# A change to a kernel

A Trainium2 kernel in raw Bass. Each change is traced through the code before it is run; then its result is given, and at the end why.

## The inputs

The reference program's inputs, by name, type and shape:

~~~text
x: float32 [32, 64, 1024]
itok_B_0_15: int32 [32]
L0_cond_weights: float32 [16, 64, 64]
L0_ffn_w: float32 [1024, 1024]
L0_ffn_b: float32 [1024]
L1_cond_weights: float32 [16, 64, 64]
L1_ffn_q_weight: int32 [1024, 1024]
L1_ffn_q_scale: float32 [16384]
L1_ffn_bias: float32 [1024]
L1_ffn_lora_A: float32 [8, 1024]
L1_ffn_lora_B: float32 [1024, 8]
~~~

## The kernel

This version passes the check below. Parts that the changes do not touch are left out, as marked.

~~~python
from contextlib import ExitStack
import numpy as np
import concourse.bass as bass
from concourse import mybir
F32 = mybir.dt.float32
F32R = mybir.dt.float32r
I32 = mybir.dt.int32
I8 = mybir.dt.int8
ALU = mybir.AluOpType
ACT = mybir.ActivationFunctionType
P = 128
BANK = 512
# ... lines 13 to 25 left out
        for _ in range(200):
# ... lines 27 to 46 left out
def build(nc, x, itok, mix0, w0, b0, mix1, q_weight, q_scale, b1, lora_a, lora_b, out):
    B, C, T = x.shape
# ... lines 49 to 51 left out
    NT = B * C // P
    KB = T // P
    NH = T // BANK
    HB = KB // NH
    ND = KB * NH
# ... lines 57 to 60 left out
    SP = 3
    NM = 4
# ... lines 63 to 69 stand in the diff
    out_v = out.rearrange("(t s) c f -> t (s c) f", s=2)
    w0_v = w0.rearrange("(k p) o -> k p o", p=P)
    q_v = q_weight.rearrange("(h o p) (k i) -> h k p o i", h=NH, p=P, i=P)
    scale_v = q_scale.rearrange("(o p g) -> p o g", p=P, g=G)
    lora_b_v = lora_b.rearrange("(o p) r -> p o r", p=P)
# ... lines 75 to 104 stand in the diff
        def ps(name, shape):
            return ctx.enter_context(nc.psum_tensor(name, shape, F32))
        def sem(name):
            return ctx.enter_context(nc.semaphore(name))
        X = sb("X", [P, XS, T], F32)
        hh = sb("hh", [P, 2, KB, P], F32R)
        hl = sb("hl", [P, 2, KB, P], F32R)
        ys = sb("ys", [P, F, BANK], F32)
        col_scale = sb("col_scale", [P, T], F32)
        bias = sb("bias", [P, T], F32)
        mix = sb("mix", [P, NM, P], F32)
        loraA = sb("loraA", [P, T], F32R)
# ... lines 117 to 124 stand in the diff
        side_n = sb("side_n", [P, BANK], F32)
        b_raw = sb("b_raw", [P, KB, R], F32)
# ... lines 127 to 134 stand in the diff
        with ExitStack() as first_use:
            w_in = sb("w_in", [P, KB, T], F32, first_use)
            h23 = sb("h23", [P, 2, 2, KB, P], F32R, first_use)
            a_in = sb("a_in", [P, T], F32, first_use)
# ... lines 139 to 149 stand in the diff
            return hh[:, g % 2, :, :]
        def low(g):
            if g in (2, 3):
                return h23[:, 1, g - 2, :, :]
            return hl[:, g % 2, :, :]
        def x_of(g):
            if g < F:
                return x_first[:, g, :]
            return X[:, g % XS, :]
        def half(g, n):
            return x_of(g)[:, n * BANK:(n + 1) * BANK]
        def side(o, part):
            places = {A12: (0, 0), A11: (0, 1), S2: (1, 0), S3: (1, 1)}
# ... lines 163 to 170 stand in the diff
        acc = ps("acc", [P, F, BANK])
        spare = ps("spare", [P, 2, BANK])
        wT = acc[:, 3, :].rearrange("p (b c) -> p b c", b=HB)
        wT_flat = acc[:, 3, :]
# ... lines 175 to 181 stand in the diff
            return turned(g, h).rearrange("p b c -> p (b c)")
        def flat(h):
# ... lines 184 to 186 left out
        s_xin = [sem(f"s_xin{k}") for k in range(XS)]
        s_spill = [sem(f"s_spill{t}") for t in range(F)]
        s_left = [sem(f"s_left{k}") for k in range(XS)]
        s_win = [sem(f"s_win{i}") for i in range(NH * KB)]
# ... lines 191 to 200 left out
        s_xT = sem("s_xT")
        s_hh = sem("s_hh")
        s_hl = sem("s_hl")
        s_acc = sem("s_acc")
        s_ys = sem("s_ys")
        s_xb = sem("s_xb")
# ... lines 207 to 211 left out
        s_c21 = sem("s_c21")
# ... lines 213 to 229 left out
        s_line = sem("s_line")
        s_max = sem("s_max")
# ... lines 232 to 251 stand in the diff
            if g < F:
                eng.wait_ge(s_x0[g], 16)
# ... lines 254 to 261 stand in the diff
            return max(a for a in range(NTK) if TAKES[a][1] == tile and TAKES[a][2] is not None
                       and n in (None, TAKES[a][2]))
        block = ctx.enter_context(nc.Block())
        @block.sync
        def _(sp):
            def load_x(g):
                if g < F:
                    sp.dma_start(x_of(g), x_v[g]).then_inc(s_x0[g], 16)
                    return
                if g // XS > 1:
                    sp.wait_ge(s_left[g % XS], left_count(g - XS))
                src = out_v[g - NT] if g >= NT else x_v[g]
                sp.dma_start(x_of(g), src).then_inc(s_xin[g % XS], 16)
            def load_mix(g):
                need(sp, s_xT, NH * (g - NM + 1))
                table = mix1 if g >= NT else mix0
                for s in range(2):
                    c = sp.value_load(tok[0:1, 2 * (g % NT) + s:2 * (g % NT) + s + 1],
                                      min_val=0, max_val=NCOND - 1)
                    sp.dma_start(mix[s * C:(s + 1) * C, g % NM, s * C:(s + 1) * C],
                                 table[bass.ds(c, 1)].rearrange("a c d -> c (a d)")
                                 ).then_inc(s_mix[g % NM], 16)
            def load_q(d):
                k, n = PIECES[d]
                need(sp, s_qmid, d - 1)
                sp.dma_start(q_raw[:, d % 2, :, :], q_v[n, k]).then_inc(s_qin[d % 2], 16)
# ... lines 288 to 299 stand in the diff
            sp.dma_start(tok[:, :], itok.rearrange("(a b) -> a b", a=1)).then_inc(s_tok, 16)
            load_x(0)
            sp.wait_ge(s_tok, 16)
            sp.wait_ge(s_fill, 1)
            load_mix(0)
            load_x(1)
            load_mix(1)
            load_x(2)
            load_mix(2)
            load_x(3)
            load_mix(3)
            for k in range(KB):
                sp.dma_start(w_raw(k, 1), w0_v[k][:, BANK:T]).then_inc(s_win[KB + k], 16)
            sp.dma_start(bias[:, :], b0.rearrange("(a f) -> a f", a=1).to_broadcast([P, T])
                         ).then_inc(s_b0, 16)
            sp.wait_ge(s_fill, 4)
            for r in range(4):
                sp.dma_start(a_raw[32 * r:32 * r + R, :], lora_a).then_inc(s_ain, 16)
            load_q(0)
            load_q(1)
            sp.dma_start(scales[:, :, :], scale_v).then_inc(s_scales, 16)
# ... lines 321 to 328 left out
            for g in range(F, NT):
# ... lines 330 to 333 left out
                if g == F:
                    for t in range(F):
                        spill(t)
                else:
                    spill(g - 1)
                    load_x(g + 3)
# ... lines 340 to 357 stand in the diff
                store_half(NP - 1, tile, n)
            for t in range(F):
                sp.wait_ge(s_spill[t], 16)
            for k in range(XS):
                g = max(g for g in range(F, LAST + 1) if g % XS == k)
                sp.wait_ge(s_left[k], left_count(g))
        @block.gpsimd
        def _(pool):
            def add_bias(g):
                arrived(pool, g)
                pool.wait_ge(s_b1 if g >= NT else s_b0, 16)
                pool.wait_ge(s_xT, NH * (g + 1))
                pool.tensor_tensor(x_of(g), x_of(g), bias[:, :], ALU.add).then_inc(s_xb, 1)
            def result_half(q):
                t, n = q % F, q // F
                pool.wait_ge(s_xb, t + 1)
                pool.wait_ge(s_ys, q + 1)
                pool.tensor_tensor(half(t, n), half(t, n), ys[:, t, :], ALU.add).then_inc(s_res0, 1)
            def result(g):
                pool.wait_ge(s_xb, g + 1)
                pool.wait_ge(s_ys, NH * (g + 1))
                at = NH * g % F
                pool.tensor_tensor(x_of(g), x_of(g),
                                   ys[:, at:at + NH, :].rearrange("p a f -> p (a f)"), ALU.add
                                   ).then_inc(s_res0, NH)
            def sums(n, start, stop):
                cols = slice(n * BANK, (n + 1) * BANK)
                for j in range(start, stop):
                    pool.wait_ge(s_abs, n * KB + j + 1)
                    if j == 1:
                        pool.tensor_tensor(col_scale[:, cols], w_raw(ABS[0], n), w_raw(ABS[1], n),
                                           ALU.add).then_inc(s_sum, 1)
                    else:
                        pool.wait_ge(s_sum, n * (KB - 1) + j - 1)
                        pool.tensor_tensor(col_scale[:, cols], col_scale[:, cols],
                                           w_raw(ABS[j], n), ALU.add).then_inc(s_sum, 1)
            def weight(d):
# ... lines 395 to 397 left out
                pool.tensor_tensor(lev, lev, side_n[:, :], ALU.subtract).then_inc(s_lev, 1)
                pool.wait_ge(s_lev, d + 1)
                sc = scales[:, n * HB:(n + 1) * HB, 2 * k:2 * k + 2].unsqueeze(3).to_broadcast(
                    [P, HB, 2, P // 2])
                lev4 = lev.rearrange("p (o g i) -> p o g i", o=HB, g=2)
                pool.tensor_tensor(lev4, lev4, sc, ALU.mult).then_inc(s_wn, 1)
            def weights_of(m):
# ... lines 405 to 421 stand in the diff
                pool.tensor_tensor(side(o, 1).rearrange("p b c -> p (b c)"), plain(i),
                                   side(o, 0).rearrange("p b c -> p (b c)").bitcast(F32), ALU.subtract
# ... lines 424 to 432 stand in the diff
            pool.affine_select(out=ident[:, :], in_=ident[:, :], compare_op=ALU.not_equal, fill=1.0,
                               base=0, pattern=[[-1, P]], channel_multiplier=1).then_inc(s_ident, 1)
            sums(0, 1, KB)
            add_bias(0)
            sums(1, 1, 4)
            add_bias(1)
            sums(1, 4, KB)
# ... lines 440 to 444 left out
            pool.tensor_tensor(loraA[64:P, :], a_raw[64:P, :], loraA[64:P, :].bitcast(F32),
                               ALU.subtract).then_inc(s_al, 1)
# ... lines 447 to 452 left out
            add_bias(3)
# ... lines 454 to 458 left out
            weights_of(5)
            add_bias(F)
# ... lines 461 to 490 stand in the diff
        def _(act):
            def high_x(g, h):
                act.wait_ge(s_xT, NH * g + h + 1)
                if g >= F and h == 0:
                    act.wait_ge(s_acc, F + g - 3 if g < F + 2 else NH * (g - 1))
                act.activation(high(g)[:, h * HB:(h + 1) * HB, :], turned(g, h), ACT.Copy
                               ).then_inc(s_hh, 1)
            def signs(n, k):
# ... lines 499 to 502 left out
                act.wait_ge(s_sign, n * len(SIGNED) + SIGNED.index(k) + 1)
            def absolute(n, k):
                if k in BOTH:
                    act.wait_ge(s_T0, n * KB + k + 1)
# ... lines 507 to 511 left out
            def lines(start, stop):
                for u in range(start, stop):
                    d, number = divmod(u, 2 * NL + 1)
                    parity = d % 2
                    number -= 1
                    if number < 0:
                        act.wait_ge(s_qin[parity], 16 * (d // 2 + 1))
                        need(act, s_line, 2 * NL * (d - 1))
                        act.activation(q_mid[:, parity, :],
                                       q_raw[:, parity, :, :].rearrange("p o i -> p (o i)"), ACT.Copy,
                                       bias=-float(NF4_ZERO)).then_inc(s_qmid, 1)
                        continue
                    sign, j = divmod(number, NL)
                    slope, offset = (above, below)[sign][j]
                    if number == 0:
                        act.wait_ge(s_qmid, d + 1)
                    if j == 0 and sign == 0:
                        need(act, s_wT, d - SP + 1)
                        dst = side_p[:, d % SP, :]
                    elif j == 0:
                        need(act, s_lev, d)
                        dst = side_n[:, :]
                    else:
                        c = NC * sign + j - 1
                        need(act, s_max, 2 * NC * d + c - LR + 1)
                        if d == 0:
                            act.wait_ge(s_T0, NH * KB)
# ... lines 539 to 589 stand in the diff
                               ).then_inc(s_sideh, 1)
            def copy_product(p):
                act.wait_ge(s_prod, NPR * p + 2)
                if p == 0:
                    act.wait_ge(s_res0, NH * NT)
                else:
                    act.wait_ge(s_take, taken(p - 1, 2))
                act.activation(sum_of(2), acc[:, PRODUCTS[1][2], :], ACT.Copy).then_inc(s_p1, 1)
            def left_sides(p):
                high_A(p, A12, 1)
                high_A(p, A11, 0)
                copy_A21(p)
                for i in range(1, 5):
                    high_S(p, i)
                high_A(p, A22, 1)
            act.dma_start(b_raw[:, :, :], lora_b_v).then_inc(s_bin, 16)
            for k in range(KB):
                act.dma_start(w_raw(k, 0), w0_v[k][:, 0:BANK]).then_inc(s_win[k], 16)
# ... lines 608 to 641 left out
            absolute(1, 6)
# ... lines 643 to 649 stand in the diff
                    for h in range(NH):
                        act.wait_ge(s_bT, h + 1)
                        act.activation(loraB[:, h * BANK:(h + 1) * BANK], flat(h), ACT.Copy
                                       ).then_inc(s_loraB, 1)
# ... lines 654 to 666 stand in the diff
                if p + 1 < NP:
                    left_sides(p + 1)
        @block.vector
        def _(dve):
            def low_x(g, h):
                dve.wait_ge(s_hh, NH * g + h + 1)
                blocks = slice(h * HB, (h + 1) * HB)
                dve.tensor_tensor(low(g)[:, blocks, :], turned(g, h),
                                  high(g)[:, blocks, :].bitcast(F32), ALU.subtract
                                  ).then_inc(s_hl, 1)
            def ternary(n, k):
                i = n * KB + k
                if k in SIGNED:
                    dve.wait_ge(s_abs, n * KB + ABS.index(k) + 1)
                else:
                    dve.wait_ge(s_win[i], 16)
                    need(dve, s_T0, i - 1)
                    dve.tensor_scalar(spare[:, i % 2, :], w_raw(k, n), -THRESHOLD, None, ALU.is_le
                                      ).then_inc(s_neg, 1)
                    dve.wait_ge(s_neg, n * len(BOTH) + BOTH.index(k) + 1)
                dve.scalar_tensor_tensor(T0[:, n, k, :], w_raw(k, n), THRESHOLD, spare[:, i % 2, :],
                                         ALU.is_ge, ALU.mult if k in SIGNED else ALU.subtract
                                         ).then_inc(s_T0, 1)
# ... lines 690 to 695 stand in the diff
                                  col_scale[:, n * BANK:(n + 1) * BANK], ALU.mult).then_inc(s_ys, 1)
            def maxima(start, stop):
                for v in range(start, stop):
                    d, c = divmod(v, 2 * NC)
                    sign, j = divmod(c, NC)
                    dst = side_n[:, :] if sign else side_p[:, d % SP, :]
                    dve.wait_ge(s_line, 2 * NL * d + NL * sign + j + 2)
                    if j == 0:
                        ins = dve.scalar_tensor_tensor(dst, dst, 0.0, spare[:, c % LR, :],
                                                       ALU.max, ALU.max)
                    else:
# ... lines 707 to 747 stand in the diff
                    dve.wait_ge(s_c21, p + 1)
                    dve.wait_ge(s_xT, NH * (g + 2))
                    ins = dve.tensor_tensor(plain(1), turned_flat(g + 1, 1), plain(0), ALU.add)
                if i == 2:
                    dve.wait_ge(s_S, 4 * p + 1)
                    ins = dve.tensor_tensor(plain(2), plain(1), turned_flat(g, 0), ALU.subtract)
                if i == 3:
                    ins = dve.tensor_tensor(plain(3), turned_flat(g, 0), plain(0), ALU.subtract)
# ... lines 756 to 759 left out
            def take(p, a):
                i, tile, n = TAKES[a]
                dve.wait_ge(s_prod, NPR * p + i + 1)
                bank = acc[:, PRODUCTS[i][2], :]
                if i == 1:
                    dve.wait_ge(s_p1, p + 1)
                if n is None:
# ... lines 767 to 771 left out
                        dve.wait_ge(s_take, taken(p, 2))
# ... lines 773 to 786 stand in the diff
                dve.memset(where, value).then_inc(s_fill, 1)
# ... lines 788 to 795 left out
            for c in (32, 96):
                dve.tensor_tensor(b_wide[:, :, c:c + R], b_raw[:, :, :], b_wide[:, :, 0:R],
                                  ALU.subtract).then_inc(s_b4, 1)
# ... lines 799 to 816 left out
            leave_y(0)
            leave_y(1)
            for k in range(4, KB):
# ... lines 820 to 847 stand in the diff
                    take(p, a)
                    if p + 1 < NP and a == 5:
                        low_A(p + 1, A12, 1)
                        low_A(p + 1, A11, 0)
                    if p + 1 < NP and a == 6:
                        for i in range(1, 5):
                            sum_S(p + 1, i)
                if p + 1 < NP:
                    low_A(p + 1, A22, 1)
        @block.tensor
        def _(pe):
            def mixed(g):
                pe.wait_ge(s_mix[g % NM], 32 * (g // NM + 1))
                arrived(pe, g)
                if g == 2 or g == 3:
# ... lines 863 to 874 stand in the diff
                    mm = pe.matmul(turned(g, k // HB)[:, k % HB, :], x_of(g)[:, k * P:(k + 1) * P],
                                   mix[:, g % NM, :], start=True, stop=True)
                    if k % HB == HB - 1:
                        mm.then_inc(s_xT, 1)
            def first(g, n, h):
# ... lines 880 to 885 left out
                for k in range(h * HB, (h + 1) * HB):
                    pe.wait_ge(s_T0, n * KB + k + 1)
                    for j, a in enumerate((high(g), low(g))):
                        mm = pe.matmul(acc[:, bank_of(q), :], a[:, k, :], T0[:, n, k, :],
                                       start=(k == 0 and j == 0), stop=(k == KB - 1 and j == 1))
                if h == 1:
                    mm.then_inc(s_acc, 1)
            def main(g, n):
                q = NH * g + n
                bank_free(pe, q)
# ... lines 896 to 904 stand in the diff
                    pe.wait_ge(s_Al, 3 * p + {A12: 1, A11: 2, A22: 3}[o])
# ... lines 906 to 917 stand in the diff
                before = [k for k in had if k < i]
                if before:
# ... lines 920 to 930 stand in the diff
                left_ready(p, o)
                if p == 0:
                    right_ready(c)
                terms = [(side(o, 0), 0), (side(o, 1), 0), (side(o, 0), 1)]
                for k in range(HB):
                    for j, (a, part) in enumerate(terms):
                        mm = pe.matmul(acc[:, bank, :], a[:, k, :], w1(part, c, k),
                                       start=(k == 0 and j == 0),
                                       stop=(k == HB - 1 and j == len(terms) - 1))
                mm.then_inc(s_prod, 1)
            def column_sums(n):
                pe.wait_ge(s_sum, (n + 1) * (KB - 1))
# ... lines 943 to 946 left out
            def turn_b():
# ... lines 948 to 950 left out
                for o in range(KB):
                    mm = pe.transpose(xT[:, o // HB, o % HB, :], b_wide[:, o, :], ident[:, :])
                    if o % HB == HB - 1:
                        mm.then_inc(s_bT, 1)
            def turn_w(d):
# ... lines 956 to 963 stand in the diff
                pe.matmul(wT_flat, loraA[:, k * P:(k + 1) * P], loraB[:, n * BANK:(n + 1) * BANK],
                          start=False, stop=True).then_inc(s_wT, 1)
            mixed(0)
            mixed(1)
            first(0, 0, 0)
            mixed(2)
            first(1, 0, 0)
            mixed(3)
# ... lines 972 to 986 left out
            mixed(F)
# ... lines 988 to 1007 stand in the diff
    from concourse import mybir as _mybir
# ... lines 1009 to 1023 left out
~~~

## The check

Each version is built for the chip and then run in the instruction-level simulator with its race detector on. The run must end, and the outputs must be finite and agree with the reference within bounds. A version can fail by a data race, a semaphore race, a deadlock, NaN or inf, wrong values, a read of memory that it has not written, or a refusal by the build. The simulator fills memory that was never written with NaN and refuses most reads of bytes that still belong to an earlier tile.

## Change 1, to the kernel above

~~~diff
--- before.py
+++ after.py
@@ -63,7 +63,8 @@
     LAST = 2 * NT - 1
     F = 4
     XS = 4
-    NP = NT // 2
+    SB = NT + 4
+    NP = (2 * NT - SB) // 2
     assert C * 2 == P and NH == 2 and ND == NT and G == 16 and R == 8
     above, below = nf4_lines()
     x_v = x.rearrange("(t s) c f -> t (s c) f", s=2)
@@ -75,30 +76,36 @@
     BOTH = (2, 4, 6)
     SIGNED = tuple(k for k in range(KB) if k not in BOTH)
     ABS = (0, 1, 3, 2, 5, 4, 7, 6)
-    B11, B21, B22, T1, T2, T3, T4 = range(7)
+    B11, B21, B22, B12, T1, T2, T3, T4 = range(8)
     PIECES = [(j + HB * (r // 2), (0, 1, 1, 0)[r]) for j in range(HB) for r in range(4)]
-    ACT_READS, DVE_READS = (2, 1, 1, 1), (1, 1, 3, 2)
+    BLOCK = (B11, B12, B22, B21)
     A12, A11, S1, S2, S3, S4, A22 = range(7)
-    PRODUCTS = ((A12, B21, 0), (A11, B11, 3), (S1, T1, 1), (S2, T2, 2), (S3, T3, 0), (S4, B22, 3),
+    PRODUCTS = ((A12, B21, 3), (A11, B11, 0), (S1, T1, 1), (S2, T2, 2), (S3, T3, 3), (S4, B22, 0),
                 (A22, T4, 1))
     NPR = len(PRODUCTS)
     U, V = range(2)
     TAKES = ((0, 0, 0), (1, 0, 0), (3, U, None), (2, V, None), (4, 1, 0), (4, 1, 1), (5, 0, 1), (6, 1, 0))
     NTK = len(TAKES)
     SUMS = ((U, 1, 0), (V, 1, 1), (V, 0, 1))
-    W_ORDER = (T4, T2, B11, B21, B22, T1, T3)
-    def reads(counts, d):
-        return d // 4 * sum(counts) + sum(counts[:d % 4])
+    W_ORDER = (T1, T2, B11, B21, B22, T3, B12)
+    NTS = 12
+    COMPLETE = ((T1, 3), (T3, 5), (T2, 6), (T4, 10))
     def share(total, m):
         m = min(m, NH * NT - 3)
         whole = 3 * NH * F + 10 * (NH * (NT - F) - 3)
         return total * (3 * min(m, NH * F) + 10 * max(0, m - NH * F)) // whole
+    def sums_by(m):
+        return NTS * HB * (m - NH * NT) // (NH * (SB - NT))
     def ready_in(d):
         return next(m for m in range(NH * NT) if share(2 * NC * ND, m + 1) >= 2 * NC * (d + 1))
     def turned_in(d):
         return max(NH * F, ready_in(d) + 1)
     def bank_of(q):
+        if q >= NH * NT:
+            return (q + 3) % F
         return q % F if q < 2 * F else (q - 2 * F) % 3
+    def had_bank(q):
+        return max((p for p in range(q) if bank_of(p) == bank_of(q)), default=-1)
     with ExitStack() as ctx:
         def sb(name, shape, dt, until=ctx):
             return until.enter_context(nc.sbuf_tensor(name, shape, dt))
@@ -117,8 +124,7 @@
         loraB = sb("loraB", [P, T], F32R)
         scales = sb("scales", [P, KB, G], F32)
         ident = sb("ident", [P, P], F32)
-        sums_a = sb("sums_a", [P, BANK], F32)
-        sums_b = sb("sums_b", [P, BANK], F32)
+        ones = sb("ones", [P, P], F32)
         q_raw = sb("q_raw", [P, 2, HB, P], I32)
         q_mid = sb("q_mid", [P, 2, BANK], I8)
         side_p = sb("side_p", [P, SP, BANK], F32)
@@ -127,8 +133,9 @@
         tok = sb("tok", [1, B], I32)
         with ExitStack() as first_use:
             T0 = sb("T0", [P, NH, KB, BANK], F32R, first_use)
-        plain_sums = sb("plain_sums", [P, 5, BANK], F32)
-        sides = sb("sides", [P, NH * KB - 5, BANK], F32R)
+        W_T4 = sb("W_T4", [P, 2, HB, BANK], F32R)
+        side_S1 = sb("side_S1", [P, 2, BANK], F32R)
+        plain_sums = sb("plain_sums", [P, NH * KB - 2 * HB - 2, BANK], F32)
         with ExitStack() as first_use:
             x_first = sb("x_first", [P, F, T], F32, first_use)
         W01 = sb("W01", [P, NPR, 2, HB // 2, BANK], F32R)
@@ -139,11 +146,12 @@
             b_wide = sb("b_wide", [P, KB, P], F32, first_use)
         W23 = sb("W23", [P, NPR, 2, HB // 2, BANK], F32R)
         def w1(part, c, j):
+            if c == T4:
+                return W_T4[:, part, j, :]
             return (W01, W23)[j // 2][:, W_ORDER.index(c), part, j % 2, :]
         def w_raw(k, n):
             return w_in[:, k, n * BANK:(n + 1) * BANK]
         a_raw = a_in[:, :]
-        ones = sums_a[:, 0:P]
         def high(g):
             if g in (2, 3):
                 return h23[:, 0, g - 2, :, :]
@@ -163,8 +171,11 @@
             if o in places:
                 buf, h = places[o]
                 return (hh, hl)[part][:, buf, h * HB:(h + 1) * HB, :]
-            at = {S1: 1, S4: 3, A22: 5}[o]
-            return sides[:, at + part, :].rearrange("p (b c) -> p b c", b=HB)
+            if o == S1:
+                at = side_S1[:, part, :]
+            else:
+                at = w1(part, B12, {S4: 0, A22: 2}[o])
+            return at.rearrange("p (b c) -> p b c", b=HB)
         def plain(i):
             return plain_sums[:, i, :]
         xT = ps("xT", [P, NH, HB, P])
@@ -175,7 +186,7 @@
         def turned(g, h):
             if g in (1, 3):
                 return acc[:, 2 + h, :].rearrange("p (b c) -> p b c", b=HB)
-            if g >= NT and g % 2:
+            if g >= SB and g % 2:
                 return spare[:, h, :].rearrange("p (b c) -> p b c", b=HB)
             return xT[:, h, :, :]
         def turned_flat(g, h):
@@ -232,20 +243,24 @@
         s_lev = sem("s_lev")
         s_wn = sem("s_wn")
         s_wT = sem("s_wT")
-        s_wact = sem("s_wact")
-        s_wdve = sem("s_wdve")
+        s_Wh = sem("s_Wh")
+        s_Wl = sem("s_Wl")
+        s_res1 = sem("s_res1")
+        s_T = sem("s_T")
         s_Th = sem("s_Th")
-        s_Tl14 = sem("s_Tl14")
-        s_Tl32 = sem("s_Tl32")
         def need(eng, s, v):
             if v > 0:
                 eng.wait_ge(s, v)
         def bank_free(eng, q):
-            left = q - F if q < 3 * F - 1 else q - 3
-            if left >= 0:
+            left = had_bank(q)
+            if left >= NH * NT:
+                eng.wait_ge(s_res1, left - NH * NT + 1)
+            elif left >= 0:
                 eng.wait_ge(s_ys, left + 1)
         def tile_done(eng, t):
             eng.wait_ge(s_res0, F + t + 1 if t < F else NH * (t + 1))
+        def t_plain(c):
+            return plain({T1: 1, T3: 3, T2: 4, T4: 5}[c])
         def sum_of(i):
             return ys[:, i, :]
         def arrived(eng, g):
@@ -254,8 +269,7 @@
             else:
                 eng.wait_ge(s_xin[g % XS], 16 * (g // XS))
         def left_count(g):
-            stores = g // XS
-            return 16 * (stores + (1 if g >= NT + 2 * (NP - 1) else 0))
+            return 16 * (g // XS + (1 if g >= SB + 2 * (NP - 1) else 0))
         def taken(p, a):
             return NTK * p + a + 1
         def last_of(tile, n=None):
@@ -288,12 +302,15 @@
             def spill(t):
                 tile_done(sp, t)
                 sp.dma_start(out_v[t], x_of(t)).then_inc(s_spill[t] if t < F else s_left[t % XS], 16)
+            def store_one(g):
+                sp.wait_ge(s_res1, NH * (g - NT + 1))
+                sp.dma_start(out_v[g - NT], x_of(g)).then_inc(s_left[g % XS], 16)
             def store(p, tile):
-                g = NT + 2 * p + tile
+                g = SB + 2 * p + tile
                 sp.wait_ge(s_take, taken(p, last_of(tile)))
                 sp.dma_start(out_v[g - NT], x_of(g)).then_inc(s_left[g % XS], 16)
             def store_half(p, tile, n):
-                g = NT + 2 * p + tile
+                g = SB + 2 * p + tile
                 sp.wait_ge(s_take, taken(p, last_of(tile, n)))
                 sp.dma_start(out_v[g - NT][:, n * BANK:(n + 1) * BANK], half(g, n)
                              ).then_inc(s_left[g % XS], 16)
@@ -340,18 +357,26 @@
             sp.wait_ge(s_xb, NT)
             sp.dma_start(bias[:, :], b1.rearrange("(a f) -> a f", a=1).to_broadcast([P, T])
                          ).then_inc(s_b1, 16)
-            load_mix(NT + 3)
-            spill(NT - 1)
-            load_x(NT + 3)
+            for g in range(NT, SB):
+                load_mix(g + 3)
+                if g == NT:
+                    spill(NT - 1)
+                else:
+                    store_one(g - 1)
+                load_x(g + 3)
+            load_mix(SB + 3)
             for p in range(NP):
-                if p + 2 < NP:
-                    load_mix(NT + 2 * p + 4)
-                    load_mix(NT + 2 * p + 5)
-                if p > 0:
+                if p == 0:
+                    store_one(SB - 1)
+                    load_x(SB + 3)
+                else:
+                    if p + 1 < NP:
+                        load_mix(SB + 2 * p + 2)
+                        load_mix(SB + 2 * p + 3)
                     store(p - 1, 1)
                     if p + 1 < NP:
-                        load_x(NT + 2 * p + 2)
-                        load_x(NT + 2 * p + 3)
+                        load_x(SB + 2 * p + 2)
+                        load_x(SB + 2 * p + 3)
                 if p + 1 < NP:
                     store(p, 0)
             for tile, n in ((0, 0), (1, 1), (0, 1), (1, 0)):
@@ -405,17 +430,6 @@
                 for d in range(ND):
                     if ready_in(d) == m:
                         weight(d)
-            def low_sums_of(m):
-                for d in range(ND):
-                    if turned_in(d) == m - 1 and d % 4 in (1, 3):
-                        j, last = d // 4, d % 4 == 3
-                        pool.wait_ge(s_Th, 4 * j + (4 if last else 1))
-                        if d == 3:
-                            pool.wait_ge(s_spill[0], 16)
-                            pool.wait_ge(s_spill[1], 16)
-                        c = T4 if last else T1
-                        pool.tensor_tensor(w1(1, c, j), sums_a[:, :], w1(0, c, j).bitcast(F32),
-                                           ALU.subtract).then_inc(s_Tl14, 1)
             def low_side(p, i):
                 o = (S1, S2, S3, S4)[i - 1]
                 pool.wait_ge(s_sideh, NPR * p + o + 1)
@@ -424,9 +438,9 @@
                                    ).then_inc(s_Sl, 1)
             def add_sum(p, i):
                 which, tile, n = SUMS[i]
-                pool.wait_ge(s_xb, NT + 2 * p + tile + 1)
+                pool.wait_ge(s_xb, SB + 2 * p + tile + 1)
                 pool.wait_ge(s_take, taken(p, 2 + which))
-                t = half(NT + 2 * p + tile, n)
+                t = half(SB + 2 * p + tile, n)
                 pool.tensor_tensor(t, t, sum_of(which), ALU.add).then_inc(s_sum2, 1)
             pool.memset(ident[:, :], 0.0).then_inc(s_zero, 1)
             pool.wait_ge(s_zero, 1)
@@ -461,30 +475,27 @@
             weights_of(6)
             result_half(F + 2)
             weights_of(7)
-            for g in range(F, NT):
+            for g in range(F, SB):
                 if g == F:
                     result_half(F + 3)
-                else:
+                elif g <= NT:
                     result(g - 1)
                 weights_of(NH * g)
-                low_sums_of(NH * g)
                 add_bias(g + 1)
                 weights_of(NH * g + 1)
-                low_sums_of(NH * g + 1)
             low_side(0, 1)
-            result(NT - 1)
             low_side(0, 2)
-            add_bias(NT + 1)
+            add_bias(SB + 1)
             low_side(0, 3)
             low_side(0, 4)
             for p in range(NP):
                 for i in range(len(SUMS)):
                     add_sum(p, i)
                 if p + 1 < NP:
-                    add_bias(NT + 2 * p + 2)
+                    add_bias(SB + 2 * p + 2)
                     low_side(p + 1, 1)
                     low_side(p + 1, 2)
-                    add_bias(NT + 2 * p + 3)
+                    add_bias(SB + 2 * p + 3)
                     low_side(p + 1, 3)
                     low_side(p + 1, 4)
         @block.scalar
@@ -539,51 +550,41 @@
                         dst = spare[:, c % LR, :]
                     act.activation(dst, q_mid[:, parity, :], ACT.Copy, scale=slope, bias=offset
                                    ).then_inc(s_line, 1)
-            def piece(d):
-                j, r = divmod(d, 4)
+            def high_w(d):
                 act.wait_ge(s_wT, d + 1)
                 if d == 0:
                     act.wait_ge(s_acc, NH * F)
-                if r != 1:
-                    act.activation(w1(0, (B11, None, B22, B21)[r], j), wT_flat, ACT.Copy
-                                   ).then_inc(s_wact, 1)
-                if r == 0:
-                    need(act, s_Tl14, 2 * j)
-                    act.activation(sums_a[:, :], wT_flat, ACT.Copy).then_inc(s_wact, 1)
-                if r == 1:
-                    need(act, s_Tl32, 2 * j)
-                    act.activation(sums_b[:, :], wT_flat, ACT.Copy).then_inc(s_wact, 1)
-            def high_sums(d):
-                j, r = divmod(d, 4)
-                todo = {1: ((2, T1, sums_a),), 2: ((4, T3, sums_b), (5, T2, sums_a)),
-                        3: ((7, T4, sums_a),)}
-                for i, c, src in todo.get(r, ()):
-                    act.wait_ge(s_wdve, sum(DVE_READS) * j + i)
-                    if j == 0 and c == T2:
-                        act.wait_ge(s_spill[2], 16)
-                    if j == 0 and c == T4:
-                        act.wait_ge(s_spill[0], 16)
-                    act.activation(w1(0, c, j), src[:, :], ACT.Copy).then_inc(s_Th, 1)
+                act.activation(w1(0, BLOCK[d % 4], d // 4), wT_flat, ACT.Copy).then_inc(s_Wh, 1)
+            def high_sums(start, stop):
+                for u in range(start, stop):
+                    j, step = divmod(u, NTS)
+                    for c, at in COMPLETE:
+                        if step + 1 == at:
+                            act.wait_ge(s_T, u + 1)
+                            if u + 1 == COMPLETE[0][1]:
+                                for t in range(F):
+                                    act.wait_ge(s_spill[t], 16)
+                            act.activation(w1(0, c, j), t_plain(c), ACT.Copy).then_inc(s_Th, 1)
             def high_A(p, o, h):
-                g = NT + 2 * p + (o == A22)
+                g = SB + 2 * p + (o == A22)
                 act.wait_ge(s_xT, NH * g + h + 1)
                 if p == 0:
-                    act.wait_ge(s_acc, NH * NT if o == A22 else NH * (NT - 1))
+                    act.wait_ge(s_acc, NH * SB if o == A22 else NH * (SB - 1))
                 else:
                     act.wait_ge(s_prod, NPR * (p - 1) + o + 1)
                 act.activation(side(o, 0), turned(g, h), ACT.Copy).then_inc(s_sideh, 1)
             def copy_A21(p):
-                act.wait_ge(s_xT, NH * (NT + 2 * p + 1) + 1)
+                act.wait_ge(s_xT, NH * (SB + 2 * p + 1) + 1)
                 if p == 0:
-                    act.wait_ge(s_acc, NH * NT - 1)
+                    act.wait_ge(s_T, NTS * HB)
                 else:
                     act.wait_ge(s_S, 4 * p)
-                act.activation(plain(0), turned_flat(NT + 2 * p + 1, 0), ACT.Copy).then_inc(s_c21, 1)
+                act.activation(plain(0), turned_flat(SB + 2 * p + 1, 0), ACT.Copy).then_inc(s_c21, 1)
             def high_S(p, i):
                 o = (S1, S2, S3, S4)[i - 1]
                 act.wait_ge(s_S, 4 * p + i)
                 if p == 0:
-                    act.wait_ge(s_acc, NH * NT - 1 if o == S1 else NH * NT)
+                    act.wait_ge(s_acc, NH * SB)
                 else:
                     act.wait_ge(s_prod, NPR * (p - 1) + o + 1)
                 act.activation(side(o, 0).rearrange("p b c -> p (b c)"), plain(i), ACT.Copy
@@ -643,7 +644,7 @@
             act.wait_ge(s_ain, 64)
             act.activation(loraA[:, :], a_raw, ACT.Copy).then_inc(s_ah, 1)
             per = (2 * NL + 1) * ND
-            for g in range(NT):
+            for g in range(SB):
                 if g == 1:
                     colscale(1)
                 if g == 2:
@@ -654,13 +655,13 @@
                 for m in (NH * g, NH * g + 1):
                     for d in range(ND):
                         if turned_in(d) == m - 1:
-                            piece(d)
-                    if F - 1 <= g < NT - 1:
+                            high_w(d)
+                    if F - 1 <= g < SB - 1:
                         high_x(g + 1, m % NH)
-                    lines(share(per, m), share(per, m + 1))
-                    for d in range(ND):
-                        if turned_in(d) == m - 1:
-                            high_sums(d)
+                    if g < NT:
+                        lines(share(per, m), share(per, m + 1))
+                    else:
+                        high_sums(sums_by(m), sums_by(m + 1))
             left_sides(0)
             for p in range(NP):
                 copy_product(p)
@@ -690,6 +691,12 @@
             def leave_y(q):
                 n = q // F if q < 2 * F else q % NH
                 dve.wait_ge(s_acc, q + 1)
+                if q >= NH * NT:
+                    g = q // NH
+                    dve.wait_ge(s_xb, g + 1)
+                    dve.tensor_tensor(half(g, n), half(g, n), acc[:, bank_of(q), :], ALU.add
+                                      ).then_inc(s_res1, 1)
+                    return
                 dve.wait_ge(s_colscale, n + 1)
                 need(dve, s_res0, q - F + 1)
                 dve.tensor_tensor(ys[:, q % F, :], acc[:, bank_of(q), :],
@@ -707,41 +714,56 @@
                         dve.wait_ge(s_max, v)
                         ins = dve.tensor_tensor(dst, dst, spare[:, c % LR, :], ALU.max)
                     ins.then_inc(s_max, 1)
-            def piece(d):
-                j, r = divmod(d, 4)
-                dve.wait_ge(s_wact, reads(ACT_READS, d + 1))
-                if r != 1:
-                    c = (B11, None, B22, B21)[r]
-                    dve.tensor_tensor(w1(1, c, j), wT_flat, w1(0, c, j).bitcast(F32),
-                                      ALU.subtract).then_inc(s_wdve, 1)
-                if r == 1:
-                    dve.tensor_tensor(sums_a[:, :], wT_flat, sums_a[:, :], ALU.subtract
-                                      ).then_inc(s_wdve, 1)
-                if r == 2:
-                    dve.tensor_tensor(sums_b[:, :], wT_flat, sums_b[:, :], ALU.subtract
-                                      ).then_inc(s_wdve, 1)
-                    dve.wait_ge(s_Tl14, 2 * j + 1)
-                    dve.tensor_tensor(sums_a[:, :], wT_flat, sums_a[:, :], ALU.subtract
-                                      ).then_inc(s_wdve, 1)
-                if r == 3:
-                    dve.wait_ge(s_Tl32, 2 * j + 2)
-                    dve.tensor_tensor(sums_a[:, :], wT_flat, sums_a[:, :], ALU.subtract
-                                      ).then_inc(s_wdve, 1)
-            def low_sums(d):
-                j = d // 4
-                for i, c, src in ((2, T3, sums_b), (3, T2, sums_a)):
-                    dve.wait_ge(s_Th, 4 * j + i)
-                    if j == 0 and c == T2:
-                        dve.wait_ge(s_spill[3], 16)
-                    dve.tensor_tensor(w1(1, c, j), src[:, :], w1(0, c, j).bitcast(F32),
-                                      ALU.subtract).then_inc(s_Tl32, 1)
+            def low_w(d):
+                at = (BLOCK[d % 4], d // 4)
+                dve.wait_ge(s_Wh, d + 1)
+                dve.tensor_tensor(w1(1, *at), wT_flat, w1(0, *at).bitcast(F32), ALU.subtract
+                                  ).then_inc(s_Wl, 1)
+            def sums_of_blocks(start, stop):
+                for u in range(start, stop):
+                    j, step = divmod(u, NTS)
+                    def block(c, part):
+                        return w1(part, c, j).bitcast(F32)
+                    def combine(out, a, b, op, after):
+                        dve.wait_ge(s_T, NTS * j + after) if j or after else None
+                        dve.tensor_tensor(out, a, b, op).then_inc(s_T, 1)
+                    def low_part(c):
+                        dve.wait_ge(s_Th, 4 * j + 1 + [i for i, _ in COMPLETE].index(c))
+                        dve.tensor_tensor(w1(1, c, j), t_plain(c), block(c, 0), ALU.subtract
+                                          ).then_inc(s_T, 1)
+                    if step == 0:
+                        dve.wait_ge(s_Wl, 4 * (j + 1))
+                        dve.wait_ge(s_acc, NH * NT)
+                        combine(plain(0), block(B12, 0), block(B12, 1), ALU.add, 0)
+                    elif step == 1:
+                        combine(plain(1), plain(0), block(B11, 0), ALU.subtract, 1)
+                    elif step == 2:
+                        combine(plain(1), plain(1), block(B11, 1), ALU.subtract, 2)
+                    elif step == 3:
+                        combine(plain(2), block(B22, 0), block(B22, 1), ALU.add, 0)
+                    elif step == 4:
+                        combine(plain(3), plain(2), plain(0), ALU.subtract, 4)
+                    elif step == 5:
+                        combine(plain(4), plain(2), plain(1), ALU.subtract, 4)
+                    elif step == 6:
+                        low_part(T1)
+                    elif step == 7:
+                        combine(plain(5), block(B21, 0), plain(4), ALU.subtract, 6)
+                    elif step == 8:
+                        low_part(T3)
+                    elif step == 9:
+                        combine(plain(5), plain(5), block(B21, 1), ALU.add, 8)
+                    elif step == 10:
+                        low_part(T2)
+                    else:
+                        low_part(T4)
             def low_A(p, o, h):
-                g = NT + 2 * p + (o == A22)
+                g = SB + 2 * p + (o == A22)
                 dve.wait_ge(s_sideh, NPR * p + o + 1)
                 dve.tensor_tensor(side(o, 1), turned(g, h), side(o, 0).bitcast(F32), ALU.subtract
                                   ).then_inc(s_Al, 1)
             def sum_S(p, i):
-                g = NT + 2 * p
+                g = SB + 2 * p
                 if p > 0:
                     dve.wait_ge(s_Sl, 4 * (p - 1) + i)
                 if i == 1:
@@ -773,14 +795,14 @@
                     dve.tensor_tensor(sum_of(tile), bank, sum_of(2 if tile == U else U), ALU.add
                                       ).then_inc(s_take, 1)
                     return
-                dve.wait_ge(s_xb, NT + 2 * p + tile + 1)
+                dve.wait_ge(s_xb, SB + 2 * p + tile + 1)
                 earlier = [b for b in range(a) if TAKES[b][1:] == (tile, n)]
                 if earlier:
                     dve.wait_ge(s_take, taken(p, earlier[-1]))
                 summed = [b for b in range(len(SUMS)) if SUMS[b][1:] == (tile, n)]
                 if summed:
                     dve.wait_ge(s_sum2, len(SUMS) * p + summed[0] + 1)
-                t = half(NT + 2 * p + tile, n)
+                t = half(SB + 2 * p + tile, n)
                 dve.tensor_tensor(t, t, bank, ALU.add).then_inc(s_take, 1)
             for where, value in ((mix[:, :, :], 0.0), (b_wide[:, :, :], 0.0), (ones[:, :], 1.0),
                                  (a_raw, 0.0)):
@@ -820,28 +842,28 @@
                 ternary(1, k)
             leave_y(2)
             per = 2 * NC * ND
-            for g in range(NT):
+            for g in range(SB):
                 for m in (NH * g, NH * g + 1):
                     if g >= F:
                         leave_y(m - 1)
                     for d in range(ND):
                         if turned_in(d) == m - 1:
-                            piece(d)
-                    if F - 1 <= g < NT - 1:
+                            low_w(d)
+                    if F - 1 <= g < SB - 1:
                         low_x(g + 1, m % NH)
-                    elif m == NH * NT - 2:
+                    elif m == NH * SB - 2:
                         low_A(0, A12, 1)
                         low_A(0, A11, 0)
-                    elif m == NH * NT - 1:
+                    if g < NT:
+                        maxima(share(per, m), share(per, m + 1))
+                    else:
+                        sums_of_blocks(sums_by(m), sums_by(m + 1))
+                    if m == NH * SB - 1:
                         for i in range(1, 5):
                             sum_S(0, i)
-                    maxima(share(per, m), share(per, m + 1))
-                    for d in range(ND):
-                        if turned_in(d) == m - 1 and d % 4 == 2:
-                            low_sums(d)
                     if g < F and m % NH == 0:
                         leave_y(F - 1 + g)
-            leave_y(NH * NT - 1)
+            leave_y(NH * SB - 1)
             low_A(0, A22, 1)
             for p in range(NP):
                 for a in range(NTK):
@@ -863,12 +885,12 @@
                     pe.wait_ge(s_hl, NH * (g - 1))
                 elif g == F:
                     pe.wait_ge(s_loraB, NH)
-                elif F < g <= NT:
+                elif F < g <= SB:
                     pe.wait_ge(s_hl, NH * g)
-                elif g == NT + 1:
+                elif g == SB + 1:
                     pe.wait_ge(s_max, 2 * NC * ND)
-                elif g > NT + 1:
-                    p = (g - NT) // 2 - 1
+                elif g > SB + 1:
+                    p = (g - SB) // 2 - 1
                     pe.wait_ge(s_S, 4 * (p + 1))
                     pe.wait_ge(s_Al, 3 * p + (3 if g % 2 else 2))
                 for k in range(KB):
@@ -896,9 +918,18 @@
                 if n == 0:
                     pe.wait_ge(s_hl, NH * (g + 1))
                 for k in range(KB):
-                    for j, a in enumerate((high(g), low(g))):
-                        mm = pe.matmul(acc[:, bank_of(q), :], a[:, k, :], T0[:, n, k, :],
-                                       start=(k == 0 and j == 0), stop=(k == KB - 1 and j == 1))
+                    if g < NT:
+                        terms = [(high(g), T0[:, n, k, :]), (low(g), T0[:, n, k, :])]
+                    else:
+                        if g == NT:
+                            pe.wait_ge(s_Wl, PIECES.index((k, n)) + 1)
+                        c = ((B11, B12), (B21, B22))[k // HB][n]
+                        wh, wl = w1(0, c, k % HB), w1(1, c, k % HB)
+                        terms = [(high(g), wh), (low(g), wh), (high(g), wl)]
+                    for j, (a, b) in enumerate(terms):
+                        mm = pe.matmul(acc[:, bank_of(q), :], a[:, k, :], b,
+                                       start=(k == 0 and j == 0),
+                                       stop=(k == KB - 1 and j == len(terms) - 1))
                 mm.then_inc(s_acc, 1)
             def left_ready(p, o):
                 if o in (A12, A11, A22):
@@ -906,12 +937,8 @@
                 else:
                     pe.wait_ge(s_Sl, 4 * p + {S1: 1, S2: 2, S3: 3, S4: 4}[o])
             def right_ready(c):
-                if c in (B11, B21, B22):
-                    pe.wait_ge(s_wdve, reads(DVE_READS, ND))
-                elif c in (T1, T4):
-                    pe.wait_ge(s_Tl14, 2 * HB - (c == T1))
-                else:
-                    pe.wait_ge(s_Tl32, 2 * HB - (c == T3))
+                if c in (T1, T2, T3, T4):
+                    pe.wait_ge(s_T, NTS * (HB - 1) + {T1: 7, T3: 9, T2: 11, T4: 12}[c])
             def bank_left(p, i):
                 bank = PRODUCTS[i][2]
                 had = [k for k in range(NPR) if PRODUCTS[k][2] == bank]
@@ -920,11 +947,9 @@
                     pe.wait_ge(s_take, taken(p, max(a for a in range(NTK) if TAKES[a][0] == before[-1])))
                 elif p > 0:
                     pe.wait_ge(s_take, taken(p - 1, max(a for a in range(NTK) if TAKES[a][0] == had[-1])))
-                elif bank == F - 1:
-                    pe.wait_ge(s_wact, reads(ACT_READS, ND))
-                    pe.wait_ge(s_wdve, reads(DVE_READS, ND))
                 else:
-                    pe.wait_ge(s_ys, NH * NT - 2 + bank)
+                    q = max(q for q in range(NH * SB) if bank_of(q) == bank)
+                    pe.wait_ge(s_res1, q - NH * NT + 1)
             def product(p, i):
                 o, c, bank = PRODUCTS[i]
                 bank_left(p, i)
@@ -956,8 +981,7 @@
                 k, n = PIECES[d]
                 pe.wait_ge(s_wn, d + 1)
                 pe.wait_ge(s_ys, NH * F)
-                need(pe, s_wact, reads(ACT_READS, d))
-                need(pe, s_wdve, reads(DVE_READS, d))
+                need(pe, s_Wl, d)
                 for j in range(HB):
                     pe.matmul(wT[:, j, :], side_p[:, d % SP, j * P:(j + 1) * P], ident[:, :],
                               is_transpose=True, start=(j == 0), stop=False)
@@ -988,20 +1012,20 @@
             first(3, 1, 0)
             first(3, 1, 1)
             pe.wait_ge(s_al, 1)
-            for g in range(F, NT):
+            for g in range(F, SB):
                 mixed(g + 1)
                 for n in range(NH):
                     main(g, n)
                     for d in range(ND):
                         if turned_in(d) == NH * g + n:
                             turn_w(d)
-                    if g == NT - 1 and n == 0:
-                        mixed(NT + 1)
+                    if g == SB - 1 and n == 0:
+                        mixed(SB + 1)
             for p in range(NP):
                 for i in range(NPR):
                     product(p, i)
                     if p + 1 < NP and i in (4, 5):
-                        mixed(NT + 2 * p + i - 2)
+                        mixed(SB + 2 * p + i - 2)
 def kernel(**inputs):
     import numpy as _np
     import concourse.bacc as _bacc
~~~

### Trace

1. Hunks, in order.
- Constants: `SB = NT + 4`, `NP`, block and product tables, `W_ORDER`, `NTS`, `COMPLETE`, `sums_by`, `bank_of`, `had_bank`. These set acc banks and the tile split.
- Buffers: `sums_a`/`sums_b` go, `ones` gets its own space. `W_T4`, `side_S1` and a 6-row `plain_sums` replace `plain_sums`/`sides`.
- `w1`, `side`, `turned`: T4 lives in `W_T4`, S4/A22 in B12 slots, and odd tiles use spare only from SB.
- Semaphores: `s_Wh`, `s_Wl`, `s_res1`, `s_T` replace `s_wact`, `s_wdve`, `s_Tl14`, `s_Tl32`. `bank_free` and `left_count` are rewritten.
- Sync: `store_one`, and load/store loops for tiles NT to SB-1.
- Pool: `low_sums_of` removed, loop extended to SB.
- ACT: `high_w` and `high_sums` replace `piece`; the waits in `high_A`, `copy_A21`, `high_S` change; loop to SB.
- DVE: `leave_y` second branch, `low_w`, `sums_of_blocks`, loop to SB.
- PE: `main` with three terms, `right_ready`, `bank_left`, `turn_w` waits, loop to SB.

2. Constants. `assert ... NH == 2 and ND == NT` with NH = T // 512 gives T = 1024, KB = 8, HB = 4, ND = NT = 16. So SB = 20, NP = 6, LAST = 31. `sums_by(m)` = 48*(m-32)//8 = 6*(m-32): 0 at m = 32, 36 at 38, 42 at 39, 48 at 40.

3. Space. T0 is 2*8*2 KiB = 32 KiB per partition; `W_T4` 16 + `side_S1` 4 + `plain_sums` 12 = 32 KiB. The separate buffers shrink by 4 KiB and grow by 512 B. This closes.

4. Aliasing. Is T0 still read when its bytes are rewritten? The first writer is DVE step 0, after `dve.wait_ge(s_acc, NH * NT)`, and ACT's T4 copy follows `s_T`. T1 and T2 are entries 0 and 1 of W01, 8 KiB each, exactly over `x_first` (16 KiB). ACT waits for all four `s_spill[t]` at u = 2, before its first T copy, and DVE's low part follows `s_Th`. Both close.

5. Weight pieces. PIECES for j gives (j,0), (j,1), (4+j,1), (4+j,0), which matches `BLOCK = (B11, B12, B22, B21)` and the choice of `c` in `main`. The share reaches its total at m = 29, so `ready_in(15)` is 28 and `turned_in(15)` is 29; DVE runs `low_w(15)` at m = 30.

6. Bank 3. `bank_of(32)` = 35 % 4 = 3, which is also `wT`. `had_bank(32)` = 7, so `bank_free` waits only `s_ys` 8, and the first weight wait is `s_Wl` 1. Can the start matmul overwrite piece 15 while it is being read? `main(16, 0)` also waits `s_hl` >= 34. The increments to 33 and 34 come from `low_x(16, ...)`, queued on DVE after `low_w(15)` at m = 30. The Trainium skill's PSUM page calls the VectorE queue strict FIFO, but it also warns that instructions with no wait between them need care. No separate wait on `s_Wl` 16 stands before this matmul, so the cover rests on DVE finishing in queue order. That leaves a small doubt, not a found race.

7. Other banks. q = 33 to 35 wait for the exits of 29, 30, 31; q = 36 waits `s_res1` 1. In `bank_left` for p = 0, banks 3, 0, 1, 2 were last held by q = 36, 37, 38, 39, so the waits are `s_res1` 5, 6, 7, 8. These close.

8. Sync. Trips g = 16 to 19 load mixes 19 to 22, spill 15 then store 16 to 18, and load x 19 to 22. Then mix 23, `store_one(19)`, x 23. Trip p = 1 loads 24 and 25; p = 4 loads 30 and 31. `left_count(20)` = 80 is the count of tiles 4, 8, 12, 16, 20 on slot 0. Balanced.

9. Sum algebra at j = 0: plain(1) = B12 - B11 = T1 at `s_T` 3; plain(3) = B22 - B12 = T3 at 5; plain(4) = B22 - T1 = T2 at 6; plain(5) = B21 - T2 = T4 at 10. The old code formed the same four. `low_part` waits `s_Th` 4j+1 to 4j+4 in the same order as COMPLETE. Values close.

10. Mutual progress of ACT and DVE on `s_T`/`s_Th`, first trip. At m = 32 DVE runs u = 0 to 5 without needing `s_Th`; ACT waits 3, 5, 6. At m = 33 DVE runs u = 6 to 11, ACT waits 10, and DVE's last step waits `s_Th` 4. No cycle. The middle trips 34/35 and 36/37 repeat this. After m = 37 `s_T` can stand at 36.

11. Last trips, m = 38 and 39 (g = 19). Does the DVE still reach its sums? Here `F - 1 <= g < SB - 1` is false, so the branch `elif m == NH * SB - 2:` is taken at m = 38. It issues `low_A(0, A12, 1)`, and only afterwards does `sums_of_blocks(sums_by(m), sums_by(m + 1))` run, for u = 36 to 41. `low_A` begins with `dve.wait_ge(s_sideh, NPR * p + o + 1)`, that is `s_sideh` >= 1.

12. Who raises `s_sideh`? Only `high_A` and `high_S` on ACT. Their first call is in `left_sides(0)`, which stands after the whole `for g in range(SB)` loop. Before that ACT must finish `high_sums(36, 42)` at m = 38 and `high_sums(42, 48)` at m = 39. At u = 38 (j = 3, step 2) it meets `act.wait_ge(s_T, u + 1)`, that is `s_T` >= 39.

13. `s_T` is raised only by `combine` and `low_part` in `sums_of_blocks`, on DVE. Those for u = 36 and up sit behind `low_A` in DVE's queue. So DVE waits for `s_sideh` 1 with `s_T` at 36, while ACT waits for `s_T` 39 with `s_sideh` at 0. Neither queue can pass its wait, and no other engine increments either semaphore. The old order was harmless because the ACT `lines` work was all handed out by m = 28, leaving nothing in the last trips that depended on DVE's later work.

14. Remaining places. `high_A` for A12 waits `s_acc` 38, so tile 18's buffer 0 is free; S2/S3 wait 40. S4 and A22 in the B12 slots follow `s_T` 48 through `copy_A21` and `s_acc` 40. `copy_product` reads bank 0, where product 1 now lands, and DVE's take of that bank follows `s_p1`. These would close if reached. Lines 943 to 946, which use `ones`, are left out.

15. Weighing. The bank 3 reuse of step 6 rests on DVE order and is only a possible doubt. The wait cycle of steps 11 to 13 is present on every schedule: DVE stops at `low_A(0, A12, 1)` in m = 38 and ACT at u = 38 of `high_sums`. The forecast is a hang, before any Strassen product is started.

Verdict before the run: it deadlocks (chance of passing: 3 in 100).

### Result

The version deadlocked.

~~~text
DeadlockException: Deadlock detected!
simulate(): machine quiescent with 37 timeline(s) still parked — deadlock:
  core 0 I-1419: parked on SemWait { wait: SyncWait { sync_type: semaphore, id: 160, ant_name: Some("s_sideh"), wait_mode: sem_ge_imm, wait_value: Some(3), wait_reg: None }, receive_overhead_ns: 35 }
  core 0 I-2121: parked on SemWait { wait: SyncWait { sync_type: semaphore, id: 184, ant_name: Some("s_T"), wait_mode: sem_ge_imm, wait_value: Some(39), wait_reg: None }, receive_overhead_ns: 8 }
  core 0 I-2942: parked on SemWait { wait: SyncWait { sync_type: semaphore, id: 160, ant_name: Some("s_sideh"), wait_mode: sem_ge_imm, wait_value: Some(1), wait_reg: None }, receive_overhead_ns: 7 }
[cut]
~~~

## Trying a fix

Steps 11 to 13 found it: `s_sideh` >= 1 is `low_A(0, A12, 1)` and `s_T` >= 39 is `high_sums` at u = 38. `s_sideh` >= 3 is Pool's `low_side(0, 1)`, a follower. The repair puts both `low_A` calls behind DVE's last sums, matching ACT's order.

~~~diff
--- before.py
+++ after.py
@@ -852,7 +852,4 @@
                     if F - 1 <= g < SB - 1:
                         low_x(g + 1, m % NH)
-                    elif m == NH * SB - 2:
-                        low_A(0, A12, 1)
-                        low_A(0, A11, 0)
                     if g < NT:
                         maxima(share(per, m), share(per, m + 1))
@@ -860,4 +857,6 @@
                         sums_of_blocks(sums_by(m), sums_by(m + 1))
                     if m == NH * SB - 1:
+                        low_A(0, A12, 1)
+                        low_A(0, A11, 0)
                         for i in range(1, 5):
                             sum_S(0, i)
~~~

DVE now raises `s_T` to 48 before it needs `s_sideh`, so ACT can finish `high_sums` and enter `left_sides(0)`. `copy_A21` needs nothing from the moved calls, and `s_acc` 40 needs only `s_res1` 4. Counts and space are unchanged. The remaining risk is a fault the hang hid, such as the bank 3 reuse or a race in the Strassen products; it looks modest. Chance of passing: 85 in 100.

The patched version passed the check.

The pass confirms that the hang is gone; the patched version was not run on a chip. The patch cures the cycle: both calls now follow DVE's last sums. It gives up forming the A12 and A11 low halves before those sums. Issuing ACT's `high_A` calls for A12 and A11 ahead of `high_sums(36, 42)` would also break the cycle. The forecast's "`s_acc` 40 needs only `s_res1` 4" is too narrow: PE's queue also waits for `s_hl` 40 and, in `mixed(21)`, for `s_max`.

## Why change 1 failed

An in-order engine cannot reach an increment queued behind its own unmet wait. The rule comes from the code, with the skill's strict FIFO for ScalarE and VectorE queues; a chip would hang too. In the kernel before the change, ACT's last trips held no wait on DVE work queued behind `low_A`, so `left_sides(0)` could be reached.

The trace in hindsight. The forecast of a hang was right, and steps 11 to 13 decided it.

Step 13 says that the `lines` work was "all handed out by m = 28, leaving nothing in the last trips that depended on DVE's later work". That holds, but it is not the whole reason. `share` clamps m at NH * NT - 3 = 29, so `lines` is empty from m = 29, but the old ACT trip m = 30 still held `piece(15)` and `high_sums(15)`, which waits on `s_wdve`. The DVE issued its `piece(15)` before `low_A`, which is what protected it.

Step 6's doubt about bank 3 is not settled by the deadlock; the patched version keeps those lines and raised no race there in the simulator. Step 6 also credits the PSUM page with a warning about instructions with no wait between them; that warning stands on the VectorE page. Step 14's left-out lines decided nothing.

To carry over. When work that crosses two in-order engines is moved into the last trips of a loop, list each engine's waits in issue order for those trips and check that what one engine waits for is not queued on the other behind a wait that only an instruction after the first engine's own wait can meet.
